# A change to a kernel

A Trainium2 kernel in raw Bass. Each change is traced through the code before it is run; then its result is given, and at the end why.

## The inputs

The reference program's inputs, by name, type and shape:

~~~text
x: float32 [2, 1024, 256]
ctx_1024: float32 [2, 77, 256]
mask_Bx1x1xS2_ik0: int32 [2, 1, 1, 77]
mask_1x1xSxS2_ik0: int32 [1, 1, 1024, 77]
L0_xattn_Wq1: float32 [16, 256, 16]
L0_xattn_Wk1: float32 [16, 256, 16]
L0_xattn_Wv1: float32 [16, 256, 16]
L0_xattn_bv1: float32 [16, 16]
L0_xattn_Wq2: float32 [16, 256, 16]
L0_xattn_Wk2: float32 [16, 256, 16]
L0_xattn_Wv2: float32 [16, 256, 16]
L0_xattn_bv2: float32 [16, 16]
L0_xattn_g1: float32 [256]
L0_xattn_be1: float32 [256]
L0_xattn_g2: float32 [256]
L0_xattn_be2: float32 [256]
L0_xattn_g3: float32 [256]
L0_xattn_be3: float32 [256]
L0_xattn_Wf1: float32 [256, 1024]
L0_xattn_bf1: float32 [1024]
L0_xattn_Wf2: float32 [1024, 256]
L0_xattn_bf2: float32 [256]
L0_ffn_W: float32 [256, 256]
L0_ffn_b: float32 [256]
L0_ffn_lora_down: float32 [4, 100]
L0_ffn_lora_up: float32 [50, 4]
L0_ffn_down_aux: float32 [100, 256]
L0_ffn_up_aux: float32 [256, 50]
L1_xattn_Wq: float32 [256, 256]
L1_xattn_bq: float32 [256]
L1_xattn_Wk: float32 [256, 256]
L1_xattn_bk: float32 [256]
L1_xattn_Wv: float32 [256, 256]
L1_xattn_bv: float32 [256]
L1_ffn_ln1_w: float32 [256]
L1_ffn_ln1_b: float32 [256]
L1_ffn_ln2_w: float32 [256]
L1_ffn_ln2_b: float32 [256]
L1_ffn_smha_sim: float32 [256, 8]
L1_ffn_smha_gates: float32 [8]
L1_ffn_q_proj: float32 [8, 256, 128]
L1_ffn_k_proj: float32 [8, 256, 128]
L1_ffn_v_proj: float32 [8, 256, 128]
L1_ffn_o_proj: float32 [8, 128, 256]
L1_ffn_moe_sim: float32 [256, 8]
L1_ffn_moe_gates: float32 [8]
L1_ffn_w1: float32 [8, 256, 256]
L1_ffn_w2: float32 [8, 256, 256]
~~~

## The kernel

This version passes the check below. Parts that the changes do not touch are left out, as marked.

~~~python
from contextlib import ExitStack
import concourse.bass as bass
from concourse import mybir
F32 = mybir.dt.float32
F32R = mybir.dt.float32r
BF16 = mybir.dt.bfloat16
I32 = mybir.dt.int32
ALU = mybir.AluOpType
ACT = mybir.ActivationFunctionType
AX = mybir.AxisListType
P = 128
B, S, D, T = 2, 1024, 256, 77
N = B * S
TILES = N // P
TPB = S // P
HEADS, HD = 16, 16
KC = D // P
FF = 1024
FCH = FF // P
EXPERTS = 8
HA = 128
EPS = 1e-5
BIG = -3.0e38
MASKED = -1.0e9
GRP = 4
GROUPS = B * HEADS // GRP
SLOTS = 3
VW = HD + 1
ROWS = 6 * HD
QPART = [0, 1, 2, 0, 1, 0]
KPART = [0, 0, 0, 1, 1, 2]
UNITS = 2 * TILES
HH = HEADS // 2
PIECES = [(lo, min(P, HH * T - lo)) for lo in range(0, HH * T, P)]
# ... lines 35 to 43 stand in the diff
XCHUNKS = N // XCOLS
XSTEPS = 4 * XCHUNKS
TP = T + 1
def norm_order():
    for name in ("in", "g1", "g2"):
        for k in range(4):
            yield name, k
    for s in range(5):
        if s > 0:
            yield "xat", s - 1
        if s < 4:
            yield "g3", s
            yield "lin", s
    for k in range(4):
        yield "ffn", k
        yield "n1", k
    for k in range(4):
        yield "n2", k
NORMS = list(norm_order())
PLAIN = [(name, k) for name, k in NORMS if name in ("in", "lin", "xat", "ffn")]
# ... lines 64 to 76 stand in the diff
                yield "score", n - 1, tt, c, u % GRP
            if u == 1 and n > 1:
                yield "evach", n - 2, 1
            if u == OUT_AT and n > 1:
                yield "outh", n - 2, 1
            if u == 19 and n > 0:
                yield "evach", n - 1, 0
            if u == 23 and n > 0:
                yield "outh", n - 1, 0
            if n in (5, 6) and u >= 20 and u % 2 == 0 and u < 20 + 2 * NORM_PIECES:
                yield "norm", n - 5, u // 2 - 10
            if u == 20 and n in (6, 7):
                yield "turn", n - 6
            if n == 1 and 6 <= u < 16:
                yield from context_plan(u - 6)
            if n == GROUPS - 1:
                for c, first in enumerate((8, 26)):
                    at = u - first
                    if at in (0, 2):
# ... lines 96 to 105 stand in the diff
                if u == 23:
                    yield "xneg", 1
                if 24 <= u < 24 + NORM_PIECES:
                    yield "norm", 2, u - 24
                if u == 37:
                    yield "turn", 2
                if u in (39, 41):
# ... lines 113 to 131 stand in the diff
            yield ("pv", n - 1) + STEPS[-1]
    yield "evach", GROUPS - 1, 1
    yield from cross_plan()
def projection(step):
    g, at = divmod(step, 4)
    return g, at % 2, at // 2
def context_plan(at):
    if at in (0, 1):
        yield "ctxk", at
    if at in (3, 4):
        yield "ctxkm", at - 3
    if at in (7, 9):
        yield "ctxv", (at - 7) // 2
def cross_steps():
    def out(t):
        yield "xout", t
        if t % 4 == 3:
            yield "g2", t // 4, 0
    for t in range(XSTEPS):
        for j in range(GRP):
            if j == 3 and t > 0:
                yield "xevac", t - 1
            yield "xscore", t, j
            if j == 1 and t > 0:
                yield "xpv", t - 1
            if j == 2 and t >= 2:
                yield from out(t - 2)
            yield "slot", t, j
    yield from out(XSTEPS - 2)
    yield "xpv", XSTEPS - 1
    yield "xevac", XSTEPS - 1
    yield from out(XSTEPS - 1)
FILLED_STEPS = (0, 5, 6, 7, 11, 12, 13, 14)
def cross_slots():
    slots = {}
    def put(t, j, *op):
        slots.setdefault((t, j), []).append(op)
    put(0, 0, "outh", GROUPS - 1, 1)
    for piece in range(NORM_PIECES):
        put((piece + 1) // 4, (piece + 1) % 4, "norm", 3, piece)
    put(2, 3, "turn", 3)
    put(3, 1, "xq", 3, 0)
    put(3, 3, "xq", 3, 1)
    put(4, 1, "xqm", 3, 0)
    put(4, 2, "xqm", 3, 1)
    for m, (t, j) in enumerate(((2, 1), (3, 0), (3, 2), (4, 0), (4, 3), (5, 0), (5, 1), (5, 2))):
        put(t, j, "xmax", 2, m % 4, m // 4)
    put(5, 3, "xneg", 2)
    for piece, (t, j) in enumerate(((6, 0), (6, 1), (6, 2), (6, 3), (7, 0))):
        put(t, j, "g2", 0, piece + 1)
    for m, (t, j) in enumerate(((8, 2), (8, 3), (9, 0), (9, 1), (9, 2), (9, 3), (10, 0), (10, 1))):
        put(t, j, "xmax", 3, m % 4, m // 4)
    put(10, 2, "xneg", 3)
    for piece, (t, j) in enumerate(((10, 3), (11, 0), (11, 1), (11, 2), (11, 3))):
        put(t, j, "g2", 1, piece + 1)
    for m, (t, j) in enumerate(((11, 0), (11, 1), (11, 2), (11, 3))):
        put(t, j, "wf1", m)
    for step, (t, j) in enumerate(((11, 3), (12, 2), (13, 2))):
        put(t, j, "rank", step)
    for m, (t, j) in enumerate(((12, 1), (12, 3), (13, 1), (13, 3))):
        put(t, j, "ffn_in", m)
    for piece, (t, j) in enumerate(((14, 0), (14, 1), (14, 3), (15, 0), (15, 1))):
        put(t, j, "g2", 2, piece + 1)
    return slots
def cross_plan():
    slots = cross_slots()
    for op, *at in cross_steps():
        if op == "slot":
            yield from slots.get(tuple(at), [])
        else:
            yield (op, *at)
def build(nc, a, out):
    ctx = ExitStack()
    with ctx:
# ... lines 206 to 217 left out
        ARENA = sb("ARENA", [P, 31696], F32)
        TRR = nc.alloc_sbuf_tensor_at("TRR", [P, KC, N], F32R, offset=tr_at)
        PS = ctx.enter_context(nc.psum_tensor("PS", [P, 8, 512], F32))
        def bc(name):
            return BC[:, BCAST.index(name), :]
# ... lines 223 to 264 left out
        PROB = [region(18432 + 512 * s, 512) for s in range(8)]
# ... lines 266 to 269 left out
        mrest = region(30128, P, parts=GRP * TPB)
        mparts = region(30256, 3 * P, parts=GRP * TPB).bitcast(BF16).rearrange("p (u c s) -> p u c s", u=2, c=3)
        negm = region(30640, 2 * GRP * TPB, "p (u m) -> p u m", u=2)
        rsum = region(30704, GRP * TPB)
# ... lines 274 to 293 left out
        MASKS = region(4096, 616).bitcast(I32).rearrange("p (i t) -> p i t", i=TPB)
# ... lines 295 to 298 left out
        WF1P = [part(f"WF1P{w}", lo, 2048, "p (k f) -> p k f", k=KC) for w, lo in enumerate((18432, 16384))]
        WF2 = region(9280, 2048, "p (f d) -> p f d", f=FCH)
        WF2P = [part(f"WF2P{w}", lo, 2048, "p (f d) -> p f d", f=FCH) for w, lo in enumerate((11328, 9280))]
        HT = [part(f"HT{w}", lo, 4096, "p (f s) -> p f s", f=FCH) for w, lo in enumerate((23504, 27600))]
        HTF = [region(20992 + 512 * s, 512) for s in range(4)]
        TRG = [nc.alloc_sbuf_tensor_at(f"TRG{s}", [P, KC, 512], F32R, offset=w6_at + 4 * at)[:, :, :] for s, at in enumerate((1248, 0))]
# ... lines 305 to 313 left out
        WQKVP = [part(f"WQKVP{w}", lo, 6144, "p (k e f) -> p k e f", k=KC, e=EXPERTS) for w, lo in enumerate((21456, 15312))]
        WO = region(27600, 2048, "p (e f) -> p e f", e=EXPERTS)
        W1 = region(15312, 4096, "p (k e f) -> p k e f", k=KC, e=EXPERTS)
        W1P = [part(f"W1P{w}", lo, 4096, "p (k e f) -> p k e f", k=KC, e=EXPERTS) for w, lo in enumerate((19408, 15312))]
        W2 = region(23504, 4096, "p (e k f) -> p e k f", e=EXPERTS, k=KC)
        W2P = [part(f"W2P{w}", lo, 4096, "p (e k f) -> p e k f", e=EXPERTS, k=KC) for w, lo in enumerate((0, 23504))]
        TRP = [[TRR[:, :, :], part(f"TRL{n}", lo, 4096, "p (k s) -> p k s", k=KC)] for n, lo in enumerate((0, 10240))]
# ... lines 321 to 326 left out
        PT1 = W6[:, 2048:3072].rearrange("p (t s) -> p t s", t=TPB)
# ... lines 328 to 340 left out
        dve_chain = sem("dve_chain")
# ... lines 342 to 356 left out
        cleared = sem("cleared")
# ... lines 358 to 387 left out
        ht_ready = sem("ht_ready")
# ... lines 389 to 411 left out
        def claim(key, banks, readers=1, signals=1):
            waits = {}
            for k in banks:
                if k in last_use:
                    first, count = last_use[k]
                    waits[first] = max(waits.get(first, 0), count)
# ... lines 418 to 426 left out
        def arrived(eng, key):
            eng.wait_ge(bank_full[uses[key][0]], uses[key][1])
        def released(ins, key):
            ins.then_inc(bank_free[uses[key][0]], 1)
        def drained(eng, key):
            eng.wait_ge(bank_free[uses[key][0]], uses[key][2])
        def normalized(eng, name, i):
            if (name, i // 4) in PLAIN:
                eng.wait_ge(plain_ready, 4 * PLAIN.index((name, i // 4)) + i % 4 + 1)
            else:
                eng.wait_ge(ln_ready, 4 * SCALED.index((name, i // 4)) + i % 4 + 1)
# ... lines 438 to 448 left out
        def _(pe):
            def mm(o, lhsT, rhs, start=True, stop=True, **kw):
                return nc.tensor.matmul(o, lhsT, rhs, start=start, stop=stop, **kw)
            def mm3(o, lhs, rhs, pieces=KC):
                terms = [(k, l, r) for k in range(pieces) for l, r in ((0, 0), (0, 1), (1, 0))]
                for n, (k, l, r) in enumerate(terms):
                    ins = mm(o, lhs(l, k), rhs(r, k), start=n == 0, stop=n == len(terms) - 1)
                return ins
            def busy(count, bank):
                rhs = identb[:, :].unsqueeze(1).broadcast_to([P, 4, P])
                for _ in range(count):
                    mm(PS[:, bank, :].rearrange("p (r s) -> p r s", r=4), identb[:, :], rhs)
            def turn(name, norm, src, c, banks=(0, 1), wait=0):
                for i in range(4 * c, 4 * c + 4):
# ... lines 463 to 466 left out
                    normalized(pe, norm, i)
# ... lines 468 to 480 left out
            def project(b, step):
# ... lines 482 to 496 left out
                elif step > 8:
                    loaded(pe, "wv1")
                    for m in (2 * step - 18, 2 * step - 17):
                        i = TPB * b + m
# ... lines 501 to 505 left out
            for step in range(PROJ_STEPS):
                project(0, step)
# ... lines 508 to 556 left out
                filled(ins, "simsum")
            def low_rank(step, bank):
                if step == 0:
                    loaded(pe, "lora")
                    claim("l1", [bank])
                    filled(mm(PS[0:4, bank, 0:D], LDT, DAUX), "l1")
                elif step == 1:
                    drained(pe, "l1")
                    claim("l2", [bank])
                    filled(mm(PS[0:50, bank, 0:D], LUT, LD1), "l2")
                else:
                    drained(pe, "l2")
                    claim("l3", [bank])
                    for k in range(KC):
                        ins = mm(PS[:, bank, D * k:D * k + D], LD2[:, P * k:P * k + P], UPT)
                    filled(ins, "l3")
            turn_of = [0]
            def wide(n):
                first = turn_of[0] + (n - 1) * (turn_of[0] % 2)
                first %= 4
                turn_of[0] = (first + n) % 4
                return first
            ring = 0
            pe.wait_ge(consts, 2)
            for op, n, *at in attention_plan():
                slot, b = n % SLOTS, n // 4
                if op == "project":
                    project(1, *at)
                elif op == "max":
                    j, st = at
                    if (j, st) == (0, 0):
                        if n == 0:
                            claim("idle", [0], 0, 0)
                            busy(8, 0)
                        pe.wait_ge(pack_in[slot], 12 * 16 * (n // SLOTS + 1))
                    need = st // 4 + 1
                    first = wide(need)
                    claim(("max", n, j, st), list(range(first, first + need)))
                    for c in range(st // 4 + 1):
                        cols = min(512, P * (st + 1) - 512 * c)
                        diag = c == st // 4
                        ins = mm(PS[:, first + c, 0:cols], PACKQ[slot][0:ROWS, j, P * st:P * st + P],
                                 PACKK[slot][0:ROWS, j, 512 * c:512 * c + cols], stop=not diag)
                        if diag:
                            ins = mm(PS[:, first + c, cols - P:cols], identb[:, :], maskq[:, :], start=False)
                    filled(ins, ("max", n, j, st))
                elif op == "neg":
                    first = wide(1)
                    claim(("neg", n), [first])
                    drained(pe, ("max", n, GRP - 1, ROW_ORDER[-1]))
                    filled(nc.tensor.transpose(PS[0:GRP * TPB, first, 0:P], negm[:, n % 2, :], ident[:, :]), ("neg", n))
                    if n == 0:
# ... lines 609 to 615 stand in the diff
                        pe.wait_ge(mrows_in[slot], 3 * 16 * (n // SLOTS + 1))
                    lo = max(P * tt, 512 * c)
                    w = 512 * c + 512 - lo
                    bank = (4, 5, 7)[ring % 3]
                    claim(("score", n, tt, c, j), [bank])
                    ins = mm(PS[:, bank, 0:w], PACKK[slot][0:ROWS + 3, j, P * tt:P * tt + P],
                             PACKQ[slot][0:ROWS + 3, j, lo:lo + w])
                    filled(ins, ("score", n, tt, c, j))
# ... lines 624 to 644 stand in the diff
                    first = wide(2)
                    claim(("turn", n), [first, first + 1])
                    for i in range(4):
                        for k in range(KC):
                            col = P * (2 * (i % 2) + k)
                            ins = nc.tensor.transpose(PS[:, first + i // 2, col:col + P],
                                                      H[:, 4 * n + i, P * k:P * k + P], ident[:, :])
                    filled(ins, ("turn", n))
                elif op == "ctxk":
                    context(n, wide(1), w6(4), "wk2")
                elif op == "ctxv":
                    loaded(pe, "wv2")
                    first = wide(1)
                    claim(("xv2", n), [first])
                    for k in range(KC):
                        ins = mm(PS[0:T, first, 0:D], ctxT[:, k, T * n:T * n + T], w6(5)[:, k, :], start=k == 0, stop=k == KC - 1)
                    filled(ins, ("xv2", n))
                elif op == "xq":
                    drained(pe, ("turn", n))
                    queries(n, at[0], wide(1), w6(3), "wq2")
                elif op == "xmax":
                    i, hh = at
                    first = wide(2)
                    claim(("xmax", n, i, hh), [first, first + 1])
                    if i == 0:
                        pe.wait_ge(xpack_in[2 * n + hh], 6 * 16)
                        pe.wait_ge(keys_in, 12 * 16)
                    for h in range(HH):
                        ins = mm(PS[:, first + h // 4, T * (h % 4):T * (h % 4) + T], XPACK[n][hh][0:ROWS, h, P * i:P * i + P],
                                 XKEYS[0:ROWS, HH * hh + h, n // 2, 0:T])
                    filled(ins, ("xmax", n, i, hh))
                elif op == "xneg":
                    first = wide(1)
                    claim(("xneg", n), [first])
                    drained(pe, ("xmax", n, 3, 1))
                    filled(nc.tensor.transpose(PS[0:64, first, 0:P], xnegm[:, n % 2, :], ident[:, :]), ("xneg", n))
                elif op == "xscore":
                    c, q, j = n // 4, n % 4, at[0]
                    bank = (4, 5, 7)[ring % 3]
                    claim(("xs", n, j), [bank])
                    if (q, j) == (0, 0):
                        pe.wait_ge(xrows_in[c], 6 * 16)
                        pe.wait_ge(keys_ones, 1)
                    filled(mm(PS[0:T, bank, :], XKEYS[0:ROWS + 3, GRP * q + j, c // 2, 0:T],
                              XPACK[c][q // 2][0:ROWS + 3, GRP * (q % 2) + j, :]), ("xs", n, j))
                    ring += 1
                elif op == "xpv":
                    if n == 0:
                        pe.wait_ge(vx_ready, B)
                    bank = 6
                    claim(("xv", n), [bank])
# ... lines 696 to 700 left out
                elif op == "xout":
                    drained(pe, ("xv", n))
                    first = wide(1)
                    claim(("xo", n), [first])
                    for i in range(4):
                        ins = nc.tensor.transpose(PS[:, first, P * i:P * i + P], XOUT[n % 2][:, P * i:P * i + P], ident[:, :])
                    filled(ins, ("xo", n))
                elif op == "rank":
                    low_rank(n, wide(1))
                elif op == "outh":
                    half = at[0]
                    drained(pe, ("values", n, half))
                    first = wide(1)
                    claim(("out", n, half), [first])
                    for i in range(4):
                        ins = nc.tensor.transpose(PS[:, first, P * i:P * i + P],
                                                  OTS[:, 512 * half + P * i:512 * half + P * i + P], ident[:, :])
                    filled(ins, ("out", n, half))
# ... lines 719 to 726 left out
            def cross():
                pe.wait_ge(kv_ready, 2 * B)
                def scores(u):
# ... lines 730 to 733 left out
                    for m in range(2):
                        ins = mm(PS[:, 2 * g + m, 0:4 * T], QT[:, g, P * i:P * i + P], KBD[:, i // TPB, g, 4 * m:4 * m + 4, :])
                    filled(ins, ("sx", u))
                def context_values():
                    wv = W3[:, 1, :, :]
                    loaded(pe, "wv3")
                    for b in range(B):
                        pe.wait_ge(crep_ready, b + 1)
                        crep = CREP[b].rearrange("p k h t -> p k (h t)")
                        for j, (lo, rows) in enumerate(PIECES):
# ... lines 744 to 752 left out
                def turn_probs(u):
                    pe.wait_ge(ex_ready, u + 1)
                    ex = EX[u % 4].rearrange("p h t -> p (h t)")
                    for m in range(2):
                        claim(("px", u, m), [4 + m])
                        for j, (lo, rows) in list(enumerate(PIECES))[4 * m:4 * m + 4]:
# ... lines 759 to 761 left out
                def values(u):
# ... lines 763 to 769 left out
                    for j, (lo, rows) in enumerate(PIECES):
                        ins = mm(PS[:, 6 + t % 2, VW * HH * g:VW * HH * (g + 1)], PTS[u % 4][0:rows, j, :],
                                 VBD[0:rows, t // TPB, g, j, :, :], start=j == 0, stop=j == len(PIECES) - 1)
# ... lines 773 to 841 left out
            def row_scores(i):
                b, st = i // TPB, i % TPB
                drained(pe, ("qk1", i))
                claim(("s1", i), [0, 1])
                for c in range(st // 4 + 1):
                    cols = min(512, P * (st + 1) - 512 * c)
                    diag = c == st // 4
# ... lines 849 to 854 left out
            for i in range(TILES + 2):
# ... lines 856 to 864 left out
                if i < TILES:
                    drained(pe, ("s1", i))
                    claim(("p1", i), [2, 3])
                    for tt in range(i % TPB + 1):
                        ins = nc.tensor.transpose(PS[:, 2 + tt // 4, P * (tt % 4):P * (tt % 4) + P],
                                                  P1[i % 2][:, P * tt:P * tt + P], ident[:, :])
# ... lines 871 to 878 left out
                if i < TILES:
                    claim(("a1", i), [4])
                    drained(pe, ("p1", i))
                    for tt in range(i % TPB + 1):
                        ins = mm(PS[:, 4, 0:HA], PT1[:, tt, :], QKV[:, TPB * (i // TPB) + tt, 2 * HA:3 * HA],
                                 start=tt == 0, stop=tt == i % TPB)
# ... lines 885 to 910 left out
        def _(sp):
# ... lines 912 to 922 left out
            for n, name in enumerate(("wq2", "wk2", "wv2")):
# ... lines 924 to 927 left out
            for n, name in enumerate(("sim1", "sim2")):
                load(sp, "sims", sims[:, n, :, :], a[name].rearrange("(k p) e -> p k e", p=P))
            for n, name in enumerate(("gates1", "gates2")):
                load(sp, "gates", gates[:, n, :],
                     a[name].rearrange("(o e) -> o e", o=1).broadcast_to([P, EXPERTS]))
            def load_half_pack(n, w):
                b, h0 = n // 4, GRP * (n % 4)
                packs, order = ((PACKQ, QPART), (PACKK, KPART))[w]
                src = scratch[b, w].rearrange("(h e) c s -> c e h s", h=HEADS)
                for r, part in enumerate(order):
                    sp.dma_start(packs[n % SLOTS][HD * r:HD * r + HD, :, :],
                                 src[part, :, h0:h0 + GRP, :]).then_inc(pack_in[n % SLOTS], 16)
            def load_pack(n):
                for w in range(2):
                    load_half_pack(n, w)
            def store_parts(b, g, w, lo=0, hi=P):
                sp.wait_ge(parts_ready, 8 * b + 4 * g + w + 3)
                sp.dma_start(scratch[b, w, P * g + lo:P * g + hi, :, :], PARTS[2 * g + w][lo:hi]).then_inc(parts_out[4 * b + 2 * g + w], 16)
            for w in range(2):
                store_parts(0, 0, w, 0, GRP * HD)
            for w in range(2):
                sp.wait_ge(parts_out[w], 16)
                load_half_pack(0, w)
            for w in range(2):
                store_parts(0, 0, w, GRP * HD, P)
            for w in range(2):
                store_parts(0, 1, w)
            for w in range(2):
                sp.wait_ge(parts_out[w], 32)
            load_pack(1)
            for u in range(4):
                store_parts(1, u // 2, u % 2)
            for v in range(2, 8):
                sp.wait_ge(parts_out[v], 16)
            load_pack(2)
            def send_queries(c):
                for g in range(2):
                    sp.wait_ge(xparts_ready, 2 * c + g + 1)
                    sp.dma_start(scratchx[c, P * g:P * g + P, :, :], XPARTS[g]).then_inc(xparts_out[2 * c + g], 16)
            def load_queries(c):
                for g in range(2):
                    sp.wait_ge(xparts_out[2 * c + g], 16)
                    src = scratchx[c, P * g:P * g + P].rearrange("(h e) c s -> c e h s", h=HH)
                    for r, part in enumerate(QPART):
                        sp.dma_start(XPACK[c][g][HD * r:HD * r + HD, :, :], src[part]).then_inc(xpack_in[2 * c + g], 16)
            for n in range(GROUPS):
                if n == 2:
                    sp.wait_ge(ctx_parts, 2)
                    for g in range(2):
                        sp.dma_start(scratchk[P * g:P * g + P, :, :], KPARTS[:, g, :, :]).then_inc(ctx_out, 16)
                if n == 3:
                    sp.wait_ge(ctx_out, 2 * 16)
                    arrived(sp, ("v1", TILES - 1))
                    src = scratchk.rearrange("(h e) c (b t) -> c b e h t", h=HEADS, b=B)
                    for r, part in enumerate(KPART):
                        for b in range(B):
# ... lines 984 to 990 stand in the diff
                for r in range(3):
# ... lines 992 to 1000 stand in the diff
            send_queries(2)
            load_queries(2)
            send_queries(3)
            load_rows(sp, 2)
            arrived(sp, ("xs", 3, GRP - 1))
            load_queries(3)
            sp.wait_ge(piece_stats, 16)
            load(sp, "lora", DAUX, a["daux"])
            load(sp, "lora", UPT, a["upT"])
            load(sp, "lora", LDT, a["ldT"])
            load(sp, "lora", LUT, a["luT"])
            wload("wt", WEFF, "wt", p=P)
            wload("wf1", WF1, "wf1", p=P)
            arrived(sp, ("xv2", B - 1))
            wload("wq3", w6(5), "wq3", p=P)
            load_rows(sp, 3)
            arrived(sp, ("xs", XSTEPS - 1, GRP - 1))
            arrived(sp, ("xv", XSTEPS - 2))
            wload("wf2", WF2, "wf2", "(f p) d -> p f d", p=P)
            load(sp, "masks", MASKS, a["mask_st"].rearrange("(i p) t -> p i t", p=P))
            load(sp, "masks", MASKB,
                 a["mask_bt"].rearrange("(o b) t -> o b t", o=1).broadcast_to([P, B, T]))
            sp.wait_ge(var_ready, NORMS.index(("g2", 3)) + 1)
            for n, name in enumerate(("wk3", "wv3")):
                wload(name, W3[:, n, :, :], name, p=P)
            drained(sp, ("lin", TILES - 1))
            arrived(sp, ("vx", B - 1, len(PIECES) - 1))
            sp.wait_ge(kv_ready, 2 * B)
            load(sp, "wqkv", WQKV, a["wqkv"].rearrange("(k p) e f -> p k e f", p=P))
            wload("wo", WO, "wo", "e p f -> p e f")
            arrived(sp, ("qkv", TILES - 1, EXPERTS - 1))
            load(sp, "w1", W1, a["w1"].rearrange("(k p) e f -> p k e f", p=P))
            load(sp, "w2", W2, a["w2"].rearrange("(m p) f -> p m f", p=P).rearrange("p (e k) f -> p e k f", k=KC))
            od = out.rearrange("(i p) d -> p i d", p=P)
            for c in range(8):
                for m in (2 * c % 4, 2 * c % 4 + 1):
                    drained(sp, ("m2", EXPERTS * (c // 2) + EXPERTS - 1, m))
                sp.dma_start(od[:, 2 * c:2 * c + 2, :], X[:, 2 * c:2 * c + 2, :]).then_inc(stored, 16)
            sp.wait_ge(stored, 16 * 8)
        @block.scalar
        def _(act):
            def normalize(name, k):
                act.wait_ge(lean_ready, PLAIN.index((name, k)) + 1)
                for i in range(4 * k, 4 * k + 4):
                    nc.scalar.activation(H[:, i, :], X[:, i, :], ACT.Identity, scale=rstd[:, i:i + 1],
                                         bias=lean[:, i:i + 1]).then_inc(plain_ready, 1)
            def evacuate(name, c):
                for i in range(4 * c, 4 * c + 4):
                    evacuate_tile(name, i)
            def evacuate_tile(name, i):
                arrived(act, (name, i))
# ... lines 1052 to 1081 left out
            def project(b, step):
# ... lines 1083 to 1099 left out
            for step in range(PROJ_STEPS):
                project(0, step)
# ... lines 1102 to 1114 left out
            for op, n, *at in attention_plan():
                if op == "project":
                    project(1, *at)
                elif op == "score":
                    tt, c, j = at
                    key = ("score", n, tt, c, j)
                    w = 512 * c + 512 - max(P * tt, 512 * c)
# ... lines 1122 to 1125 left out
                    ins = nc.scalar.activation(PROB[GRP * (step % 2) + j][:, 0:w], PS[:, uses[key][0], 0:w], ACT.Exp,
# ... lines 1127 to 1135 left out
                elif op == "evach":
                    half = at[0]
                    act.wait_ge(pv_done, len(STEPS) * n + (4, len(STEPS))[half])
                    if n > 0:
                        arrived(act, ("out", n - 1, half))
                    released(nc.scalar.copy(OTS[:, 512 * half:512 * half + 512], PS[:, 6, :]), ("values", n, half))
# ... lines 1142 to 1168 left out
                elif op == "xevac":
                    key = ("xv", n)
                    arrived(act, key)
                    if n >= 2:
                        arrived(act, ("xo", n - 2))
                    else:
                        arrived(act, ("out", GROUPS - 1, n))
# ... lines 1176 to 1249 left out
            def row_probs(i):
                cols = P * (i % TPB + 1)
# ... lines 1252 to 1258 left out
            for i in range(TILES + 2):
                gate_input(1, i - 1, 8, 4)
                gate_exponentials(1, i, 8, 4)
                if i < TILES:
# ... lines 1263 to 1265 left out
                    cols = P * (i % TPB + 1)
# ... lines 1267 to 1291 left out
        def _(dve):
# ... lines 1293 to 1334 left out
            def divide_half(dst, tiles, half, shift):
                if half == 0:
                    norms[0] += 1
                    dve.wait_ge(rstd_ready, norms[0])
                for i in tiles[2 * half:2 * half + 2]:
# ... lines 1340 to 1346 left out
            def project(b, step):
# ... lines 1348 to 1364 left out
                if step > 8:
                    for i in (TPB * b + 2 * step - 18, TPB * b + 2 * step - 17):
# ... lines 1367 to 1370 left out
            for step in range(PROJ_STEPS):
                project(0, step)
            def context():
                loaded(dve, "masks")
                maskb = KEEPF[:, 0, :].unsqueeze(1)
                for b in range(B):
                    link(v.tensor_scalar(KEEPF[:, 0, :], MASKB[:, b, :], 0.0, None, ALU.not_equal))
                    link(v.tensor_scalar(KEEPF[:, TPB:2 * TPB, :], MASKS, 0.0, None, ALU.not_equal))
                    link(v.tensor_tensor(KEEP[:, TPB * b:TPB * b + TPB, :], KEEPF[:, TPB:2 * TPB, :],
                                         maskb.broadcast_to([P, TPB, T]), ALU.mult))
# ... lines 1381 to 1387 left out
            def context_values():
                bias = bc("bv3").rearrange("p (g h e) -> p g h e", g=2, h=HH)
                dve.wait_ge(vbd_clear, 1)
                for b in range(B):
                    for j, (lo, rows) in enumerate(PIECES):
# ... lines 1393 to 1399 left out
                for b in range(B):
                    for j, (lo, rows) in enumerate(PIECES):
# ... lines 1402 to 1446 left out
            def second_norm_piece(k, piece):
                tiles = batches[k]
                if piece == 0:
                    for t in range(4 * k, 4 * k + 4):
                        drained(dve, ("xo", t))
# ... lines 1452 to 1459 left out
            for op, n, *at in attention_plan():
                if op == "project":
                    project(1, *at)
                elif op == "max":
                    j, st = at
                    key = ("max", n, j, st)
                    bank = uses[key][0]
                    arrived(dve, key)
                    ins = v.tensor_reduce(negm[:, n % 2, TPB * j + st:TPB * j + st + 1],
                                          PS[:, bank:bank + 2, :].rearrange("p b s -> p (b s)")[:, 0:P * (st + 1)],
                                          AX.X, ALU.max, negate=True)
                    released(ins, key)
                elif op == "neg":
                    key = ("neg", n)
                    arrived(dve, key)
                    src = PS[0:GRP * TPB, uses[key][0], 0:P]
# ... lines 1476 to 1490 left out
                elif op == "norm":
                    if n == 0 and at[0] == 0:
                        drained(dve, ("out", GROUPS // 2 - 1, 1))
                    if n >= 2 and at[0] == 0:
                        drained(dve, ("out", GROUPS - 1, n - 2))
# ... lines 1496 to 1524 left out
                elif op == "xmax":
                    i, hh = at
                    key = ("xmax", n, i, hh)
# ... lines 1528 to 1532 left out
                elif op == "xneg":
# ... lines 1534 to 1538 left out
                    else:
                        last = GROUPS - 2 + n
# ... lines 1541 to 1548 left out
                elif op == "xout":
                    key = ("xo", n)
                    c, q = n // 4, n % 4
                    arrived(dve, key)
                    drained(dve, ("xo", n - 1) if n else ("out", GROUPS - 1, 1))
# ... lines 1554 to 1564 left out
                elif op == "outh":
                    half = at[0]
                    key = ("out", n, half)
                    arrived(dve, key)
                    if (n, half) == (0, 0):
                        for k in range(8):
                            dve.wait_ge(parts_out[k], 16 if k > 1 else 32)
                    else:
                        drained(dve, ("out", n, 0) if half else ("out", n - 1, 1))
                    src = PS[:, uses[key][0], :].rearrange("p (m e) -> p m e", e=32)
                    link(v.reciprocal(rsum[:, 0:4 * GRP], src[:, :, HD:HD + 1].rearrange("p m o -> p (m o)")))
                    c0, i0 = GRP * HD * (n % 4), TPB * (n // 4) + 4 * half
# ... lines 1577 to 1733 left out
            def row_max(i):
                arrived(dve, ("s1", i))
                s = l1s[:, i % 2, :]
                link(v.tensor_reduce(s[:, 3:4], PS[:, 0:2, :].rearrange("p b s -> p (b s)")[:, 0:P * (i % TPB + 1)],
# ... lines 1738 to 1796 left out
        def _(pool):
# ... lines 1798 to 1809 left out
            ins = g.memset(ones, 1.0)
            link(g.affine_select(out=ident[:, :], in_=ident[:, :], compare_op=ALU.not_equal, fill=1.0, base=0,
                                 pattern=[[-1, P]], channel_multiplier=1))
            g.affine_select(out=maskq[:, :], in_=maskq[:, :], compare_op=ALU.is_ge, fill=BIG, base=0,
                            pattern=[[-1, P]], channel_multiplier=1)
            link(g.affine_select(out=blockm[:, :], in_=blockm[:, :], compare_op=ALU.is_ge, fill=0.0, base=0,
                                 pattern=[[-HD, 8]], channel_multiplier=1))
            g.affine_select(out=blockm[:, :], in_=blockm[:, :], compare_op=ALU.is_ge, fill=0.0, base=HD - 1,
                            pattern=[[HD, 8]], channel_multiplier=-1)
            g.affine_select(out=lower[:, :, :], in_=lower[:, :, :], compare_op=ALU.is_gt, fill=0.0, base=0,
                            pattern=[[1, EXPERTS], [-1, EXPERTS]], channel_multiplier=0)
            g.tensor_copy(identb[:, :], ident[:, :]).then_inc(consts, 1)
            def repeat_context(b):
                ins = g.tensor_copy(CREP[b], ctxT[:, :, T * b:T * b + T].unsqueeze(2).broadcast_to([P, KC, HH, T]))
                ins.then_inc(crep_ready, 1)
            def split(raw, upper, lower, done):
                link(g.tensor_copy(upper, raw))
                g.tensor_tensor(lower, raw, upper.bitcast(F32), ALU.subtract).then_inc(done, 1)
            def lengths(n, c):
                pool.wait_ge(ss_ready, TILES * n + 4 * c + 4)
                g.tensor_tensor(ssr[:, 4 * c:4 * c + 4], ss[:, 4 * c:4 * c + 4], halfp[:, 0:4], ALU.pow).then_inc(ssr_ready, 1)
            def fill(u):
                if u >= 4:
                    arrived(pool, ("px", u - 4, 1))
                g.memset(EX[u % 4], MASKED / HD ** -0.5).then_inc(fill_ready, 1)
            def power(name, k):
                pool.wait_ge(var_ready, NORMS.index((name, k)) + 1)
                g.tensor_tensor(rstd[:, 4 * k:4 * k + 4], var[:, 4 * k:4 * k + 4], halves[:, 0:4], ALU.pow).then_inc(rstd_ready, 1)
            def lower_part(c, i):
                drained(pool, ("t_g2", i))
                if c >= 2:
                    arrived(pool, ("f1", c - 2, FCH - 1))
                g.tensor_tensor(TRG[c % 2][:, :, P * (i % 4):P * (i % 4) + P], TRGF[c][:, i % 4],
                                TRR[:, :, P * i:P * i + P].bitcast(F32), ALU.subtract).then_inc(trg_ready, 1)
            def lower_parts(c):
                for i in range(4 * c, 4 * c + 4):
                    lower_part(c, i)
            def lower_units(c, pieces):
                for f in pieces:
                    drained(pool, ("f1", c, f))
                    if c > 0 and f == 0:
                        arrived(pool, ("f2", 4 * c - 1))
                    g.tensor_tensor(HT[1][:, f, :], HTF[f % 4], HT[0][:, f, :].bitcast(F32), ALU.subtract).then_inc(ht_ready, 1)
            def self_attention():
                step = 0
                for op, n, *at in attention_plan():
                    if op == "score":
                        tt, c, j = at
                        if c == tt // 4:
                            prob = PROB[GRP * (step // GRP % 2) + j][:, 0:P]
                            drained(pool, ("score", n, tt, c, j))
# ... lines 1861 to 1867 stand in the diff
                            loaded(pool, "wf1")
                        cols = slice(n * FF // 4, (n + 1) * FF // 4)
                        split(WF1[:, :, cols], WF1P[0][:, :, cols], WF1P[1][:, :, cols], wf1_split)
                    elif op == "ffn_in":
                        lower_part(0, n)
                    elif op == "g2" and at[0] == 1:
                        power("g2", n)
                    elif op == "neg" and n == 0:
                        arrived(pool, ("v1", TILES - 1))
                        g.memset(XKEYS[ROWS:ROWS + 3, :, :, :], 1.0).then_inc(keys_ones, 1)
                        pool.wait_ge(keys_ones, 1)
                        drained(pool, "simsum")
                        g.tensor_tensor(siminv[:, :, :].rearrange("p n e -> p (n e)"), siminv[:, :, :].rearrange("p n e -> p (n e)"),
                                        halfp[:, :], ALU.pow).then_inc(sim_sum, 1)
            def clear_values():
                link(g.memset(VBD, 0.0))
                flag = VBD.rearrange("p b g j h e -> p (b g) j h e")[:, :, :, :, HD]
                link(g.memset(flag, 1.0))
                link(g.affine_select(out=flag, in_=flag, compare_op=ALU.is_ge, fill=0.0, base=0,
                                     pattern=[[0, 2 * B], [P, len(PIECES)], [-T, HH]], channel_multiplier=1))
                g.affine_select(out=flag, in_=flag, compare_op=ALU.is_ge, fill=0.0, base=T - 1,
                                pattern=[[0, 2 * B], [-P, len(PIECES)], [T, HH]], channel_multiplier=-1).then_inc(vbd_clear, 1)
            for name, k in NORMS[:NORMS.index(("ffn", 0))]:
                if name in ("g1", "g2"):
                    continue
# ... lines 1893 to 1898 stand in the diff
                    arrived(pool, ("xs", XSTEPS - 1, GRP - 1))
                    arrived(pool, ("xv", XSTEPS - 2))
                    clear_values()
                if name == "xat" and k < 3:
                    lower_units(k + 1, range(EARLY_PIECES, FCH))
                    if k < 2:
                        lower_parts(k + 2)
                power(name, k)
                if (name, k) == ("in", 3):
                    link(g.memset(VEXT[:, :, :, HD:HD + 1], 1.0))
                    for s in range(SLOTS):
                        link(g.memset(PACKK[s][ROWS:ROWS + 3, :, :], 1.0))
                    g.memset(mparts[:, :, :, :], 0.0).then_inc(consts, 1)
                    self_attention()
                if (name, k) == ("lin", 3):
                    arrived(pool, ("f2", 15))
                    for b in range(B):
                        repeat_context(b)
            for u in range(3):
                fill(u)
            for u in range(42):
                if u < UNITS:
                    h0 = HH * (u % 2)
                    pool.wait_ge(most_ready, u + 1)
                    g.tensor_tensor(EX[u % 4], EX[u % 4], mx[:, 0, h0:h0 + HH].unsqueeze(2).broadcast_to([P, HH, T]),
                                    ALU.subtract).then_inc(shift_ready, 1)
                for name, first in (("ffn", 10), ("n1", 12)):
                    c = chunk_at(u, first, 8)
                    if c is not None:
                        power(name, c)
                if u + 3 < UNITS:
                    fill(u + 3)
                c = chunk_at(u, 17, 8)
                if c is not None:
                    lengths(0, c)
                if 4 <= u < 4 + 3 * EXPERTS and (u - 4) % 3 == 0:
                    e = (u - 4) // 3
                    pool.wait_ge(wqkv_upper, e + 1)
                    g.tensor_tensor(WQKVP[1][:, :, e, :], WQKV[:, :, e, :], WQKVP[0][:, :, e, :].bitcast(F32),
                                    ALU.subtract).then_inc(wqkv_split, 1)
            def split_w2(e):
                split(W2[:, e], W2P[0][:, e], W2P[1][:, e], w2_split)
            loaded(pool, "w1")
            for k in range(4):
                for e in (2 * k, 2 * k + 1):
                    split(W1[:, :, e, :], W1P[0][:, :, e, :], W1P[1][:, :, e, :], w1_split)
                if k == 3:
                    loaded(pool, "w2")
                    arrived(pool, ("s1", TILES - 1))
                    split_w2(0)
                    split_w2(1)
                power("n2", k)
# ... lines 1951 to 1980 left out
def kernel(**inputs):
    import concourse.bacc as bacc
    from concourse.bass_utils import run_bass_kernel_spmd
# ... lines 1984 to 1991 left out
~~~

## The check

Each version is built for the chip and then run in the instruction-level simulator with its race detector on. The run must end, and the outputs must be finite and agree with the reference within bounds. A version can fail by a data race, a semaphore race, a deadlock, NaN or inf, wrong values, a read of memory that it has not written, or a refusal by the build. The simulator fills memory that was never written with NaN and refuses most reads of bytes that still belong to an earlier tile. The race detector takes semaphore waits and drains, with what follows from them, as order. Queue order serves between TensorE's matmuls and transposes, except in the row-tile case below; on another engine it does not order a compute instruction's write after an earlier compute instruction's read, whatever the distance. It also counts as data races, when nothing orders them, two engines on one PSUM bank and 32-partition quadrant, reads included; two matmuls from different row tiles of one tiling mode into one bank and quadrant; and two Pool instructions in which different Q7 cores both read or both write the same 16 partitions, the cores being counted from each operand's start partition. A wait on an engine's compute instruction covers its earlier compute instructions. Most reads of SBUF or PSUM bytes last written under another tensor's name are refused, padding included.

## Change 1, to the kernel above

~~~diff
--- before.py
+++ after.py
@@ -35,9 +35,13 @@
 PIECE_HEADS = [(lo // T, (lo + rows - 1) // T + 1) for lo, rows in PIECES]
 BCAST = ["bv1", "bv2", "g1", "be1", "g2", "be2", "g3", "be3", "bf2", "lb", "bv3",
          "n1w", "n1b", "n2w", "n2b"]
-STEPS = [(tt, c) for c in range(2) for tt in range(4 * (c + 1))]
+STEPS = [(0, 0), (3, 0), (1, 0), (2, 0), (0, 1), (7, 1), (1, 1), (6, 1), (2, 1), (5, 1), (3, 1), (4, 1)]
+FIRST_OF = [next(tt for tt, half in STEPS if half == c) for c in range(2)]
+LAST_OF = [[tt for tt, half in STEPS if half == c][-1] for c in range(2)]
+DIAGONAL = [tt for tt, c in STEPS if c == tt // 4]
+LAST_SCORE = STEPS[-1] + (3,)
 ROW_ORDER = [0, 7, 6, 1, 2, 5, 4, 3]
-LEAD, NEG_LEAD, PV_LAG, OUT_AT, STEP_WEIGHT, ROW_WEIGHT = 15, 10, 2, 6, 600, 1000
+NEG_AT, PV_LAG, OUT_AT, STEP_WEIGHT, ROW_WEIGHT = 39, 2, 6, 600, 1000
 EARLY_PIECES = 5
 PROJ_STEPS = 8 + 1 + TPB // 2
 XCOLS = 512
@@ -64,13 +68,31 @@
 SCALED = [(name, k) for name, k in NORMS if name not in ("in", "lin", "xat", "ffn")]
 NORM_PIECES = 8
 G2_PIECES = 6
+def maxima_places():
+    places = {}
+    units = len(STEPS) * GRP
+    steps_work = [STEP_WEIGHT + 512 * (c + 1) - max(P * tt, 512 * c) for tt, c in STEPS for _ in range(GRP)]
+    for m in range(GROUPS):
+        maxima = [(j, st) for j in range(GRP) for st in ROW_ORDER]
+        if m == 0:
+            for k, at in enumerate(maxima):
+                places.setdefault((0, k // 2), []).append(("max", 0) + at)
+            continue
+        window = [(m - 1, u) for u in range(NEG_AT - 1, units)] + [(m, u) for u in range(NEG_AT - 1)]
+        work = [ROW_WEIGHT + P * (st + 1) for _, st in maxima]
+        done, passed = 0, 0
+        total = sum(steps_work[u] for _, u in window)
+        for n, u in window:
+            passed += steps_work[u]
+            while done < len(maxima) and sum(work[:done + 1]) * total <= passed * sum(work):
+                places.setdefault((n, u), []).append(("max", m) + maxima[done])
+                done += 1
+        assert done == len(maxima)
+    return places
 def attention_plan():
+    places = maxima_places()
     for n in range(GROUPS + 1):
-        maxima = [(j, st) for j in range(GRP) for st in ROW_ORDER] if n < GROUPS else []
         units = len(STEPS) * GRP
-        steps_work = [STEP_WEIGHT + 512 * (c + 1) - max(P * tt, 512 * c) for tt, c in STEPS for _ in range(GRP)]
-        maxima_work = [ROW_WEIGHT + P * (st + 1) for _, st in maxima]
-        done = 0
         for u in range(units):
             if n > 0:
                 tt, c = STEPS[u // GRP]
@@ -96,10 +118,10 @@
                         yield "xq", c, at // 2
                     if at in (4, 6):
                         yield "xqm", c, at // 2 - 2
+                if u >= NEG_AT + 1:
+                    yield "xmax", 0, u % 4, u // 4 - (NEG_AT + 1) // 4
             if n == GROUPS:
-                if u < 8:
-                    yield "xmax", 0, u % 4, u // 4
-                if u == 9:
+                if u == 2:
                     yield "xneg", 0
                 if 14 <= u < 22:
                     yield "xmax", 1, (u - 14) % 4, (u - 14) // 4
@@ -113,19 +135,14 @@
                     yield "xq", 2, u // 2 - 19
                 if u in (44, 46):
                     yield "xqm", 2, u // 2 - 22
-            if n == 0:
-                for m in ((2 * u, 2 * u + 1) if u < len(maxima) // 2 else ()):
-                    yield ("max", n) + maxima[m]
-                    done += 1
-                if u < PROJ_STEPS:
-                    yield "project", n, u
-            while done < len(maxima) and (sum(maxima_work[:done + 1]) * sum(steps_work[:-LEAD])
-                                          <= sum(steps_work[:u + 1]) * sum(maxima_work)):
-                yield ("max", n) + maxima[done]
-                done += 1
-            if u == units - NEG_LEAD and n < GROUPS:
-                assert done == len(maxima)
+            if n == 0 and u < PROJ_STEPS:
+                yield from places.get((n, u), [])
+                yield "project", n, u
+            elif u != NEG_AT:
+                yield from places.get((n, u), [])
+            if u == NEG_AT and n < GROUPS:
                 yield "neg", n
+                yield from places.get((n, u), [])
             if n > 0 and u % GRP == PV_LAG and u > GRP:
                 yield ("pv", n - 1) + STEPS[u // GRP - 1]
         if n > 0:
@@ -609,7 +626,7 @@
                         gate_columns()
                 elif op == "score":
                     tt, c, j = at
-                    if (tt, c, j) == (0, 0, 0):
+                    if (tt, c, j) == STEPS[0] + (0,):
                         if n == 0:
                             claim(("idle", 1), [4], 0, 0)
                             busy(12, 4)
@@ -624,21 +641,21 @@
                     ring += 1
                 elif op == "pv":
                     tt, c = at
-                    if (tt, c) == (0, 0):
+                    if (tt, c) == (FIRST_OF[0], 0):
                         claim(("values", n, 0), [6], signals=0)
                         for i in (TPB * b + TPB - 2, TPB * b + TPB - 1):
                             drained(pe, ("v1", i))
-                    if (tt, c) == (0, 1):
+                    if (tt, c) == (FIRST_OF[1], 1):
                         claim(("values", n, 1), [6], signals=0)
                     lo = max(P * tt, 512 * c)
                     w = 512 * c + 512 - lo
                     drained(pe, ("score", n, tt, c, GRP - 1))
                     if c == tt // 4:
-                        pe.wait_ge(cleared, GRP * (TPB * n + tt + 1))
+                        pe.wait_ge(cleared, GRP * (TPB * n + DIAGONAL.index(tt) + 1))
                     for j in range(GRP):
                         ins = mm(PS[32 * j:32 * j + VW, 6, lo - 512 * c:512],
                                  VEXT[:, TPB * b + tt, GRP * (n % 4) + j, :],
-                                 PROB[GRP * (STEPS.index((tt, c)) % 2) + j][:, 0:w], start=tt == 0, stop=tt == 4 * c + 3)
+                                 PROB[GRP * (STEPS.index((tt, c)) % 2) + j][:, 0:w], start=tt == FIRST_OF[c], stop=tt == LAST_OF[c])
                     ins.then_inc(pv_done, 1)
                 elif op == "turn":
                     normalized(pe, "g1", 4 * n + 3)
@@ -984,7 +1001,7 @@
                             sp.dma_start(XKEYS[HD * r:HD * r + HD, :, b, 0:T], src[part, b]).then_inc(keys_in, 16)
                 if n == GROUPS - 1:
                     send_queries(0)
-                    arrived(sp, ("score", GROUPS - 3, TPB - 1, 1, GRP - 1))
+                    arrived(sp, ("score", GROUPS - 3) + LAST_SCORE)
                     load_queries(0)
                     send_queries(1)
                 sp.wait_ge(mparts_ready, n + 1)
@@ -992,9 +1009,9 @@
                     sp.dma_start(PACKQ[n % SLOTS][ROWS + r:ROWS + r + 1, :, :].rearrange("o j (t s) -> o (j t) s", s=P),
                                  mparts[:, n % 2, r, :]).then_inc(mrows_in[n % SLOTS], 16)
                 if 1 <= n < GROUPS - 2:
-                    arrived(sp, ("score", n - 1, TPB - 1, 1, GRP - 1))
+                    arrived(sp, ("score", n - 1) + LAST_SCORE)
                     load_pack(n + 2)
-            arrived(sp, ("score", GROUPS - 2, TPB - 1, 1, GRP - 1))
+            arrived(sp, ("score", GROUPS - 2) + LAST_SCORE)
             load_queries(1)
             load_rows(sp, 0)
             load_rows(sp, 1)
@@ -1861,7 +1878,7 @@
                             g.affine_select(out=prob, in_=prob, compare_op=ALU.is_ge, fill=0.0, base=0,
                                             pattern=[[1, P]], channel_multiplier=-1).then_inc(cleared, 1)
                         step += 1
-                    elif op == "norm" and at[0] == 0:
+                    elif op == "norm" and at[0] == 4:
                         power("g1", n)
                     elif op == "wf1":
                         if n == 0:
@@ -1893,6 +1910,7 @@
                 if name == "lin" and k < 3:
                     lower_units(k + 1, range(EARLY_PIECES))
                 if (name, k) == ("g3", 0):
+                    drained(pool, ("xo", XSTEPS - 1))
                     lower_units(0, range(FCH))
                     power("g2", 3)
                     lower_parts(1)
~~~

### Trace

1. Hunks in order.
- H1: `STEPS` is reordered. `FIRST_OF`, `LAST_OF`, `DIAGONAL` and `LAST_SCORE` are new. `LEAD` and `NEG_LEAD` give way to `NEG_AT` = 39.
- H2: `maxima_places` spreads the 32 "max" ops of group m from (m-1, u=38) to (m, u=37). It touches `negm[:, m % 2]`, banks 0-3 and `pack_in`.
- H3: "xmax" 0 moves to n=7, u=40..47. "xneg" 0 moves to n=8, u=2.
- H4: "neg" moves from u=38 to u=39 and is emitted before the maxima of that u.
- H5 and H6: the first score, the pv claims, the `cleared` count and start/stop on bank 6.
- H7 and H8: SP waits use `LAST_SCORE`.
- H9: Pool `power("g1", n)` moves from norm piece 0 to piece 4.
- H10: a new Pool wait, `drained(pool, ("xo", 15))`.

2. Constants. `FIRST_OF` = [0, 0], `LAST_OF` = [2, 4], `DIAGONAL` = [0, 3, 1, 2, 7, 6, 5, 4], `LAST_SCORE` = (4, 1, 3). The c=0 steps still fill indices 0-3, so `pv_done` at 12n+4 and 12n+12 still marks the two halves. The score test `STEPS[0] + (0,)` is (0,0,0) as before.

3. pv accumulation. Does the start matmul cover every column? Step (0,0) has lo=0, w=512. Step (0,1) has lo=512, w=512. The Trainium skill, page "PSUM — Partial Sum Buffer", states that the first matmul clears the bits of its bank and quadrant, and that later ones add where the bit is set. Each j writes 17 partitions from 32j, in its own quadrant, over all 512 columns. The later steps (3,0), (1,0) and (2,0) add on columns 384, 128 and 256 onward. The stop matmul covers only part of the bank, and the same page gives the last flag no effect. The sums come out the same in the new order.

4. `cleared`. Pool increments 4 per diagonal step, in plan order. For n=0:
- tt=0 waits for 4.
- tt=3 (second diagonal) waits for 8.
- tt=7 (fifth) waits for 20.
- tt=4 (eighth) waits for 32.

For n=7 the last wait is 256 = 8·32. The counts agree. PROB parity uses step index % 2 on PE and `step // GRP % 2` on Pool, and 12 steps per group keep the two aligned.

5. Placement of the maxima. The step weights by index are 1112, 728, 984, 856, 1112, 728, 1112, 856, 1112, 984, 1112, 1112. The sum is 11808, and ×4 gives total = 47232. The maxima work per j is 8000 + 128·36 = 12608, so the sum is 50432.
- At u=38, passed = 984. The first max (work 1128) needs 53.28M ≤ 49.63M, which is false.
- At u=39, passed = 1968 gives 99.25M, so (m, 0, 0) is placed there, after "neg" m-1.
- The second max (cumulative 3152, 148.9M) needs passed ≥ 2952, which u=40 gives with 3080.
- The window holds each u once, so at (m, 37) passed = total and the assert holds.
- For m=0 the places are u=0..15. Those below `PROJ_STEPS` = 13 use the first branch and the rest use the `elif`.

6. `negm`. "neg" n waits `drained(pe, ("max", n, 3, 3))`, placed by u=37. Max n+1 writes the other slot. Max n+2 writes slot n % 2 only after `arrived` on its matmul, which follows the transpose of "neg" n on the PE queue. A wait on that matmul covers the earlier read, so the slot reuse is ordered.

7. `pack_in`. Max (m,0,0) now waits at iteration m-1, u=39.
- SP issues `load_pack(m)` in its trip m-2, after `mparts_ready` m-1 and score (m-3, 4,1,3). PE issues the "neg" transpose behind the first and the score itself at iteration m-2, u=39 and u=47, both earlier on the PE queue.
- For m=3 (slot 0, wait 384), the load needs "neg" 1 and score 0's last, both in iteration 1.
- For m=1 and m=2 the packs come from the prologue. Pack 1 needs only batch 0 parts. Pack 2 follows "project" steps of iteration 0.
- Overwriting the slot is covered, because score (n-1)'s last follows all its maxima.

No cycle arises here.

8. SP trip 7 against the moved "xmax" 0. PE in iteration n=7 runs in this order:
- xq 0 at u=8 and 10.
- xq 1 at u=26 and 28.
- "neg" 7 at u=39.
- xmax (0,0,0) at u=40, which waits `xpack_in[0]` 96 and `keys_in` 192.

SP runs `send_queries(0)`, then `arrived(sp, ("score", 5, 4,1,3))`, produced at iteration 6, u=47, then `load_queries(0)`. The keys were loaded in trip 3. Everything precedes u=40, so the waits can be met. The indices are u=40 → (0,0), u=43 → (3,0), u=44 → (0,1), u=47 → (3,1). "xneg" 0 drains (0,3,1), which has already been emitted. `XPACK[0]` may share bytes with the PACK slot of group 5, guarded by the updated wait. The region lines are left out.

9. `xnegm` and "xneg". The DVE writes of `xnegm[:, 0]` come earlier, and the "xneg" waits sit in lines 1528-1548, which are left out. For n=0 `last = GROUPS - 2 + n` = 6. "neg" 6 lies in iteration 6 and score 6 ends at iteration 7, u=47, both before iteration 8, u=2.

10. H9, the Pool `power`. Is a cycle formed? For norm 0, piece p sits at n=5, u=20+2p, so piece 4 is at u=28. Pool waits for `var_ready`. DVE waits for `rstd_ready` in `divide_half` with half 0. Which piece calls it is left out; the g2 norm has `power` at its piece 1.
- If the divide sits before piece 4 (say u=26), Pool reaches u=28 after draining the diagonal scores up to there. In the new order only (7,1) at u=20-23 and the score at u=28 are diagonal.
- PE reaches those scores past "max" ops whose bank claims DVE releases. One max falls about every 1.5 units, so a DVE stall at an earlier piece could block PE on banks 0-3.
- With the divide at piece 4 or later, Pool's `power` precedes or meets it in plan order, and nothing blocks.

The printed lines do not show which case holds. The increment order of `rstd_ready` (g1 0..3, then g2) is unchanged. The norm 3 pieces in `cross_slots` include piece 4 at slot (1,1), before the first g2 power at (6,0).

11. H10. ("xo", 15) is the last "xout" of `cross_plan`. Pool reaches the new wait after `self_attention` ends. DVE's "xout" 15 is followed by ("g2", 3, 0), while `power("g2", 3)` comes after the wait. The release of xo 15 depends on plan ops that Pool has already served, so no cycle forms. The wait only adds order.

12. Weighing. Steps 2-7 and 11 close on printed lines. Steps 8, 9 and 10 end at lines that are left out, and the deadlock possible in step 10 is not shown by anything printed. The riskiest new access is the earlier "xmax" read of `XPACK[0]` at n=7, u=40, closed by `pe.wait_ge(xpack_in[2 * n + hh], 6 * 16)` behind `load_queries(0)`. The forecast is a pass.

Verdict before the run: it passes the check (chance of passing: 66 in 100).

### Result

The version passed the check. It also gave the right result on a Trainium2 chip.

## Why change 1 passed

A near version failed with a data race:

~~~text
RaceCondition: Single-core race (core 0)
WRITE(HT1_55) without proper synchronization with prior op READ(ARENA) which is DVE instruction #662, but this WRITE is only synchronized with DVE instructions through #658.
Prior Instruction I-13090 : DVE TensorTensor wait:S[dve_chain]>=112 out=[dt.float32@ARENA_set+3264:[[31696, 128], [256, 4], [1, 64]]] in=[dt.float32@PS_set+512:[[4096, 128], [32, 16], [1, 16]], dt.float32@ARENA_set+30704:[[31696, 128], [1, 16], [0, 16]]] op=AluOpType.mult  update:S[bank_free1]++1
[cut]
~~~

From that version to this one:

~~~diff
--- before.py
+++ after.py
@@ -1911,4 +1911,5 @@
                     lower_units(k + 1, range(EARLY_PIECES))
                 if (name, k) == ("g3", 0):
+                    drained(pool, ("xo", XSTEPS - 1))
                     lower_units(0, range(FCH))
                     power("g2", 3)
~~~

The weakest place is the reuse of ARENA bytes after cross-attention. `HT[1]` starts at 27600 and is 4096 wide, so it covers `rsum = region(30704, GRP * TPB)`. Pool's `lower_units(0, range(FCH))` writes `HT[1][:, f, :]` in pieces of 512. Piece f=6 spans 30672 to 31183 and holds `rsum`.

The near version's message names a write to HT1 and the DVE multiply I-13090, which reads ARENA at 30704 and increments `bank_free1`. Its output offset, 3264 = 12·256 + 192, likely marks the last "xout", ("xo", 15). The writer is likely Pool's `g.tensor_tensor(HT[1][:, f, :], ...)`. That write was ordered only through DVE #658, and the read is #662.

The rule comes from the check: only waits and drains, and what follows from them, order a write after another engine's read. `drained(pool, ("xo", XSTEPS - 1))` waits on the `bank_free` count of the last "xout". It therefore covers that multiply and DVE's earlier instructions before Pool touches `HT[1]`.

The starting kernel passed without this wait. Its protection was likely indirect, through `drained(pool, ("f1", c, f))` and PE's bank claims, and it likely lapsed when the new plan moved the `wide` rotation. The "f1" lines are left out, and this was not run.

The trace in hindsight. The pass rested on the wait treated in step 11, which the trace checked for cycles alone, closing with "The wait only adds order". It never compared `HT[1]` (27600 to 31695) with `rsum` (30704), so it missed the race that this wait closes. Step 12 therefore named the `XPACK[0]` read as the riskiest access instead.

No step's conclusion was found false. One remark in step 3 is too broad: in columns, the stop matmul covers only part of the bank for half 0 alone, since step (4,1) has lo=512 and w=512 and writes all 512 columns. The conclusion stands, because the page gives the last flag no effect on hardware.

Steps 8, 9 and 10 rested on left-out lines. The result settles them: the moved `power("g1", n)` forms no deadlock, and the earlier `XPACK[0]` and `xnegm` accesses raise no race in the check.

To carry over. When a schedule is reordered and a new cross-engine wait appears before a write, compute the written region's offsets and list which aliased scratch regions another engine last reads there. Orderings carried only by bank claims can lapse when the bank rotation shifts.
